# A change to a kernel

A Trainium2 kernel in raw Bass. Each change is traced through the code before it is run; then its result is given, and at the end why.

## The inputs

From the reference program:

~~~python
kernel_name = 'mk_seq_preln_d2_jaxref_r8_b7c2e4'
~~~

The reference program's inputs, by name, type and shape:

~~~text
L0_attn_x: float32 [8, 1024, 128]
L0_attn_Wq: float32 [256, 128]
L0_attn_Wkv_down: float32 [64, 128]
L0_attn_Wk_up: float32 [256, 64]
L0_attn_Wv_up: float32 [256, 64]
L0_attn_Wo: float32 [128, 256]
L0_ffn_gate_w: float32 [14, 128]
L0_ffn_w1: float32 [14, 128, 256]
L0_ffn_b1: float32 [14, 256]
L0_ffn_w2: float32 [14, 256, 128]
L0_ffn_b2: float32 [14, 128]
L1_attn_Wq: float32 [128, 128]
L1_attn_Wk: float32 [128, 128]
L1_attn_Wv: float32 [128, 128]
L1_attn_Wo: float32 [128, 128]
L1_ffn_router_w: float32 [8, 128]
L1_ffn_W1: float32 [8, 128, 512]
L1_ffn_b1: float32 [8, 512]
L1_ffn_W2: float32 [8, 512, 128]
L1_ffn_b2: float32 [8, 128]
~~~

## The kernel

This version passes the check below. Parts that the changes do not touch are left out, as marked.

~~~python
from contextlib import ExitStack
import concourse.bass as bass
from concourse import mybir
F32 = mybir.dt.float32
BF16 = mybir.dt.bfloat16
F16 = mybir.dt.float16
I32 = mybir.dt.int32
U32 = mybir.dt.uint32
ALU = mybir.AluOpType
ACT = mybir.ActivationFunctionType
AX = mybir.AxisListType
P = 128
B, T, D = 8, 1024, 128
NTOK = B * T
TILES = NTOK // P
G = 4
GT = G * P
GROUPS = TILES // G
H0, DH0, LR = 8, 32, 64
HW0 = H0 * DH0
UNITS = B * H0
KT = T // P
# ... lines 23 to 28 left out
E0, F0 = 14, 256
E1, F1 = 8, 512
BT = 256
REGION = NTOK + BT
# ... lines 33 to 76 left out
def project(nc, c, X, x_in, w, q2, k2, v0, ESCALE):
    with ExitStack() as ctx:
        def sb(name, shape, dt=F32):
            return ctx.enter_context(nc.sbuf_tensor(name, shape, dt))
# ... lines 81 to 92 left out
        p_xT = ctx.enter_context(nc.psum_tensor("pj_pxT", [P, GT], F32))
        p_lat = ctx.enter_context(nc.psum_tensor("pj_plat", [P, GT], F32))
        p_qk = ctx.enter_context(nc.psum_tensor("pj_pqk", [P, 4, GT], F32))
        p_v = ctx.enter_context(nc.psum_tensor("pj_pv", [P, G, HW0], F32))
# ... lines 97 to 105 left out
        def after(g, n=1):
# ... lines 107 to 111 left out
        def from_first(eng, sem, value):
            if not (isinstance(value, int) and value <= 0):
                eng.wait_ge(sem, value)
# ... lines 115 to 155 left out
        def _(pe):
            def turn(g):
# ... lines 158 to 160 left out
                for t in range(G):
                    mm = nc.tensor.transpose(p_xT[:, t * P:(t + 1) * P], xn[:, t, :], c["ident"][:, :])
                mm.then_inc(pxT_d, 1)
            def iteration(g):
                n = number(g)
                if exists(g):
# ... lines 167 to 170 left out
                    for cc in range(2):
                        mm = nc.tensor.matmul(p_qk[:, cc, :], wq[:, cc * P:(cc + 1) * P], xT[:, :], start=True, stop=True)
# ... lines 173 to 175 left out
                    for cc in range(2):
                        mm = nc.tensor.matmul(p_qk[:, 2 + cc, :], wku[:, cc * P:(cc + 1) * P], lat[:, :], start=True, stop=True)
# ... lines 178 to 180 left out
                if exists(g):
                    from_first(pe, v_d, n)
                    for t in range(G):
                        mm = nc.tensor.matmul(p_v[:, t, :], lat[:, t * P:(t + 1) * P], wvu[:, :], start=True, stop=True)
# ... lines 185 to 188 left out
            nc.tensor.matmul(norms[:, 0:HW0 + LR], c["ones"][:, :], squares[:, 0:HW0 + LR], start=True, stop=True)
            nc.tensor.matmul(norms[:, 512:512 + HW0], c["ones"][0:LR, :], squares[0:LR, HW0 + LR:2 * HW0 + LR],
                             start=True, stop=True).then_inc(norms_d, 1)
# ... lines 192 to 196 left out
        def _(act):
# ... lines 198 to 202 left out
            def normalise(g):
# ... lines 204 to 206 left out
                for t in range(G):
                    last = nc.scalar.activation(xn[:, t, :], x_of(g)[:, t, :], ACT.Identity,
# ... lines 209 to 231 left out
        def _(dve):
            def moments(g):
                n = number(g)
                apart(dve, x_arrived[g[1]], (g[0] + 1) * 16, passed)
                for t in range(G):
                    last = nc.vector.bn_stats(stats[:, t, :], x_of(g)[:, t, :])
                last.then_inc(stats_d, 1)
                apart(dve, stats_d, 2 * n + 1, passed)
                for t in range(G):
                    last = nc.vector.bn_aggr(mv[:, t, :], stats[:, t, :])
# ... lines 242 to 265 left out
            def bounds():
# ... lines 267 to 269 left out
                nc.vector.tensor_reduce(bound[:, 1:2], norms[:, 512:512 + HW0], AX.X, ALU.max).then_inc(bounds_d, 1)
                nc.vector.tensor_reduce(bound[:, 2:3], norms[:, HW0:HW0 + LR], AX.X, ALU.add).then_inc(bounds_d, 1)
# ... lines 272 to 277 left out
                def step(ins):
                    n[0] += 1
                    ins.then_inc(bounds_d, 1)
                    dve.wait_ge(bounds_d, n[0])
# ... lines 282 to 290 left out
            def iteration(g):
# ... lines 292 to 298 left out
                if exists(g):
# ... lines 300 to 303 left out
                    nc.vector.tensor_copy(vs[:, :, half * G:(half + 1) * G, :].rearrange("p h k d -> p k h d"),
                                          p_v[:, :, :].rearrange("p k (h d) -> p k h d", h=H0)).then_inc(v_d, 1)
# ... lines 306 to 314 left out
RING = SCORES + 1
SCORE_BANKS = tuple(i % 3 for i in range(SLOTS * SCORES - 4)) + (0, 1, 0, 2)
MAX_BANKS = tuple(i % 2 for i in range(SLOTS * RING))
POOL_SUMS = (1, 2, 3, 4)
def last_use(banks, i):
    return next(d for d in range(1, len(banks)) if banks[i - d] == banks[i])
def attend(nc, c, X, GATE, SLOT, tabs, q2, k2, v0, o0, inv0, xs, xn0, W0, w, ESCALE):
    with ExitStack() as ctx:
        def sb(name, shape, dt=F32):
            return ctx.enter_context(nc.sbuf_tensor(name, shape, dt))
        sem = semaphores(ctx, nc, "at", True)
        KA, KB = 3 * DH0, 3 * DH0 + 2
        Q = T // 4
# ... lines 328 to 340 left out
        p_o = [ctx.enter_context(nc.psum_tensor(f"p_o{i}", [P, 2, Q], F32)) for i in range(2)]
# ... lines 342 to 346 left out
        (ones_d, max_scores, max_read, max_row, max_T, max_parts, max_hi_d, max_in, scores,
         probs_d, pv_d, sum_p_d, den_d, od_d, inv_d, o_d, passed) = (
            sem(f"{n}") for n in ("ones", "max_scores", "max_read", "max_row", "max_T",
                                     "max_parts", "max_hi_d", "max_in", "scores", "probs", "pv",
                                     "sum_p", "den", "od", "inv", "o", "passed"))
        ST, NX, FIRST = KT, 3, 12
        wo, wg, oT = sb("r_wo", [P, 2, D]), sb("r_wg", [P, E0]), [sb(f"r_oT{i}", [P, 2, GT]) for i in range(2)]
        xn = [[sb(f"r_xn{i}{j}", [P, G, D]) for j in range(2)] for i in range(NX)]
# ... lines 355 to 377 stand in the diff
        rows_out = [sem(f"rows_out{i}") for i in range(NX)]
        kept = [sem(f"kept{i}") for i in range(NX)]
        PV0, O0, OD0, INV0, DEN0, SP0, ONE = SLOTS * KT, SLOTS, 2, 2, 3, len(POOL_SUMS) + 1, 1
        LOADS, LAST = 5, UNITS - 1
        block = ctx.enter_context(nc.Block())
        def from_first(eng, sem, value):
            if value > 0:
                eng.wait_ge(sem, value)
        def group_of(T_, g):
            return T_[:, g * GT:(g + 1) * GT].rearrange("p (t d) -> p t d", t=G)
        def sequence(gap, piece):
            b, rest = divmod(gap - FIRST - piece, H0)
            return b if rest == 0 and 0 <= b < B else None
        @block.sync
        def _(sp):
            def load(u):
# ... lines 394 to 398 left out
                sp.dma_start(qa[s][0:2 * DH0, :], parts(q2, slice(0, 1)).broadcast_to([DH0, 2, T])).then_inc(operands_in[s], 16)
# ... lines 400 to 422 left out
            def spread_inverses(u):
                apart(sp, inv_stored, ONE + (u + 1) * 16, passed)
                apart(sp, o_d, O0 + u - 1, passed)
                sp.dma_start(inv[u % 2][:, :], inv0[u:u + 1].rearrange("o (j q) -> (o j) q", j=4).unsqueeze(1)
                             .broadcast_to([4, DH0, Q])).then_inc(inv_in[u % 2], 16)
# ... lines 428 to 436 left out
            def keep_rows(b):
                apart(sp, xn_d, 2 * b + 2, passed)
                for i in range(2):
                    sp.dma_start(xn0[:, (2 * b + i) * GT:(2 * b + i + 1) * GT],
                                 xn[b % NX][i][:, :, :].rearrange("p t d -> p (t d)")).then_inc(kept[b % NX], 16)
# ... lines 442 to 453 left out
            sp.dma_start(W0[:, :, W:W + D], w["b2"].unsqueeze(0).broadcast_to([P, E0, D])).then_inc(weights_in, 16)
            load(SLOTS)
            sp.wait_ge(zeros_d, 1)
# ... lines 457 to 481 left out
            sp.wait_ge(tabs_d, 1 + TAIL_STEPS)
            zero_tails(sp, xs, lambda e: zeros[:, :, :], tabs, range(0, E0 // 2), E0, tails_out[0])
            sp.wait_ge(weights_in, (E0 + 4) * 16)
            sp.wait_ge(surplus_out, surplus_of(2, E0) * 16)
            for i in range(NX):
                sp.wait_ge(kept[i], len(range(i, B, NX)) * 32)
            sp.wait_ge(tails_out[0], E0 // 2 * 16)
        @block.gpsimd
        def _(pool):
            def normalise(u):
                pool.wait_ge(inv_in[u % 2], ONE + (u // 2 + 1) * 16)
# ... lines 493 to 503 stand in the diff
            def head(u):
                i = u % 2
                pool.wait_ge(den_d, DEN0 + u - 1)
# ... lines 507 to 519 left out
            nc.gpsimd.memset(zeros[:, :, :], 0.0).then_inc(zeros_d, 1)
            pool.wait_ge(zeros_d, 1)
            pool.sem_inc(sum_p_d, SP0)
            pool.sem_inc(o_d, O0)
            for u in range(UNITS):
# ... lines 525 to 531 stand in the diff
                pool.wait_ge(rows_out[i], len(range(i, B, NX)) * ST * 2 * 16)
        def max_place(s, n):
            return s * RING + (n if n < TURN else n + 1)
        def max_bank(s, n):
# ... lines 536 to 543 left out
        def _(pe):
            def max_bank_read(u, place):
                at = place % RING - last_use(MAX_BANKS, place)
                ago, at = (1, at + RING) if at < 0 else (0, at)
# ... lines 548 to 550 left out
                elif u >= ago:
                    pe.wait_ge(max_read, (u - ago) * SCORES + (at if at < TURN else at - 1) + 1)
            def max_half(u, n):
# ... lines 554 to 557 left out
                for j in range(4):
                    mm = nc.tensor.matmul(max_bank(s, n)[j * DH0:(j + 1) * DH0, :],
# ... lines 560 to 562 left out
                mm.then_inc(max_scores, 1)
# ... lines 564 to 568 left out
                nc.tensor.matmul(turn_bank(s)[0:KT, 0:P], rowmax[:, :], c["ident"][:, :], start=True, stop=True,
                                 tile_position=(0, 0)).then_inc(max_T, 1)
            def score(u, k, h):
# ... lines 572 to 578 left out
                for j in range(4):
                    cols = slice(k * P + j * DH0, k * P + (j + 1) * DH0)
                    mm = nc.tensor.matmul(score_bank(s, k, h)[j * DH0:(j + 1) * DH0, :], ka[s][:, cols], qa[s][:, q],
                                          start=True, stop=True, tile_position=(0, j * DH0))
                mm.then_inc(scores, 1)
            def spread(u, col, lhs, rhs, start, stop):
                for j in range(4):
                    mm = nc.tensor.matmul(p_o[u % 2][j * DH0:(j + 1) * DH0, col, :], lhs, rhs[:, j * Q:(j + 1) * Q],
# ... lines 587 to 593 left out
            def denominators(u):
                pe.wait_ge(sum_p_d, SP0 + (u + 1) * len(POOL_SUMS))
                spread(u, 1, c["ones"][:, 0:DH0], sum_p[u % 2], False, False)
                for k in range(len(POOL_SUMS) + 1, KT):
                    last = spread(u, 1, c["ones"][:, 0:DH0], probs[k], False, k == KT - 1)
                last.then_inc(den_d, 1)
            def key_tile(u, k):
                nxt = (u, k + 2) if k + 2 < KT else (u + 1, k + 2 - KT)
                for h in range(2):
                    if nxt[0] < UNITS:
                        score(*nxt, h)
                    if u + 2 < UNITS:
                        max_half(u + 2, 2 * k + h)
                values(u, k)
            def attention(b, i):
                pe.wait_ge(oT_in[i], (b + 1) * 32)
                if i:
                    pe.wait_ge(x_d, 2 * b + 1)
                else:
# ... lines 613 to 618 stand in the diff
                                              start=(cc == 0), stop=(cc == 1))
                mm.then_inc(y_d, 1)
            def turn(b, i):
                pe.wait_ge(xn_d, 2 * b + i + 1)
                if i:
                    pe.wait_ge(shift_d, 2 * b + 1)
# ... lines 625 to 630 stand in the diff
            def logits(b, i):
                pe.wait_ge(xT_d, 2 * b + i + 1)
                for t in range(G):
                    mm = nc.tensor.matmul(gate_ps[:, t, :], xT[:, t * P:(t + 1) * P], wg[:, :], start=True, stop=True)
                mm.then_inc(gate_d, 1)
            def ranks(b):
                pe.wait_ge(shift_d, 2 * b + 2)
# ... lines 638 to 646 stand in the diff
                    logits(b, 0)
                b = sequence(gap, 6)
                if b is not None:
                    logits(b, 1)
            def behind(gap):
                b = sequence(gap, 0)
                if b == 0:
                    pe.wait_ge(weights_in, (E0 + 4) * 16)
                if b is not None:
                    attention(b, 0)
                b = sequence(gap, 1)
                if b is not None:
                    attention(b, 1)
                b = sequence(gap, 4)
                if b is not None:
                    turn(b, 0)
# ... lines 663 to 669 stand in the diff
            pe.sem_inc(den_d, DEN0)
            pe.wait_ge(ones_d, SLOTS)
            for n in range(SCORES):
                max_half(0, n)
# ... lines 674 to 694 left out
            turn(B - 2, 0)
            logits(B - 2, 0)
            turn(B - 2, 1)
            logits(B - 2, 1)
            ranks(B - 2)
            for i in range(2):
                attention(B - 1, i)
            for i in range(2):
# ... lines 703 to 711 stand in the diff
                act.wait_ge(den_d, DEN0 + u + 1)
                act.wait_ge(o_d, O0 + u - SLOTS + 1)
                nc.scalar.copy(od[u % SLOTS][:, :, :], p_o[u % 2][:, :, :]).then_inc(od_d, 1)
# ... lines 715 to 717 left out
            def normalise(b, i, t):
                if t == 0:
                    act.wait_ge(rstd_d, 2 * b + 2)
                    from_first(act, rows_out[b % NX], b // NX * ST * 2 * 16)
                    from_first(act, kept[b % NX], b // NX * 32)
                ins = nc.scalar.activation(xn[b % NX][i][:, t, :], group_of(X, 2 * b + i)[:, t, :], ACT.Identity,
# ... lines 724 to 726 left out
            def copy_turned(b, i):
                act.wait_ge(pxT_d, 2 * b + i + 1)
                nc.scalar.copy(xT[:, :], p_r[:, :]).then_inc(xT_d, 1)
# ... lines 730 to 735 stand in the diff
                    if b is not None:
                        normalise(b, 0, k - 4)
                else:
                    b = sequence(h, 5)
                    if b is not None:
                        normalise(b, 1, k)
                if k == 6:
                    for i in range(2):
                        b = sequence(h, 5 + i)
                        if b is not None:
                            copy_turned(b, i)
# ... lines 747 to 752 stand in the diff
                    if k == 4:
                        b = sequence(u, 4)
                        if b is not None:
# ... lines 756 to 762 left out
                        act.wait_ge(sum_p_d, SP0 + (u - 1) * len(POOL_SUMS) + 1 + (POOL_SUMS.index(k) if k else 0))
                    for h in range(2):
                        act.wait_ge(scores, u * SCORES + 2 * k + h + 1)
# ... lines 766 to 771 stand in the diff
                    for t in range(G):
                        normalise(b, i, t)
# ... lines 774 to 779 stand in the diff
        @block.vector
        def _(dve):
            def half_max(u, n):
                dve.wait_ge(max_scores, u * SCORES + n + 1)
                nc.vector.reduce_max(halfmax[u % 2][:, n // 2, n % 2:n % 2 + 1], max_bank(u % SLOTS, n)[:, :], AX.X).then_inc(max_read, 1)
            def row_maxima(u):
                dve.wait_ge(max_read, (u + 1) * SCORES)
                nc.vector.reduce_max(rowmax[:, :], halfmax[u % 2][:, :, :], AX.X).then_inc(max_row, 1)
            def split_maxima(u):
# ... lines 789 to 793 left out
                nc.vector.scalar_tensor_tensor(out=max_lo[:, :], in0=turned, scalar=-1.0 / MAX_UNIT,
                                               in1=max_hi[:, :], op0=ALU.mult, op1=ALU.subtract).then_inc(max_parts, 1)
            def invert(u):
                dve.wait_ge(few_in, ONE + (u + 1) * 16)
                nc.vector.reciprocal(few[u % 2][:, :], few[u % 2][:, :]).then_inc(inv_d, 1)
            def add_attention(b, i):
                g = 2 * b + i
                dve.wait_ge(y_d, g + 1)
                nc.vector.tensor_tensor(group_of(X, g), group_of(X, g), y_ps, ALU.add).then_inc(x_d, 1)
                dve.wait_ge(x_d, g + 1)
                for t in range(G):
                    last = nc.vector.bn_stats(stats[:, i * G + t, :], group_of(X, g)[:, t, :])
                last.then_inc(stats_d, 1)
                dve.wait_ge(stats_d, 2 * g + 1)
                for t in range(G):
                    last = nc.vector.bn_aggr(mv[:, i * G + t, :], stats[:, i * G + t, :])
                last.then_inc(stats_d, 1)
# ... lines 811 to 814 left out
            def scales(b):
                dve.wait_ge(root_d, b + 1)
                nc.vector.reciprocal(rstd[:, :], rstd[:, :]).then_inc(rstd_d, 1)
# ... lines 818 to 820 left out
            def shift_logits(b, i):
                g = 2 * b + i
                dve.wait_ge(gate_d, g + 1)
                nc.vector.tensor_reduce(top[:, :], gate_ps, AX.X, ALU.max).then_inc(top_d, 1)
                dve.wait_ge(top_d, g + 1)
                nc.vector.tensor_tensor(prob[:, i * G:(i + 1) * G, :], gate_ps, top[:, :].unsqueeze(2).broadcast_to([P, G, E0]),
                                        ALU.subtract).then_inc(shift_d, 1)
            def best_two(b):
                dve.wait_ge(exp_d, b + 1)
                nc.vector.tensor_reduce(total[:, :], prob[:, :, :], AX.X, ALU.add).then_inc(choice, 1)
# ... lines 831 to 839 stand in the diff
            def find_experts(b):
                dve.wait_ge(choice, 4 * b + 4)
# ... lines 842 to 886 stand in the diff
                    shift_logits(b, 0)
                b = sequence(gap, 6)
                if b is not None:
                    shift_logits(b, 1)
                b = sequence(gap, 8)
                if b is not None:
                    find_experts(b)
                b = sequence(gap, 1)
                if b is not None:
                    add_attention(b, 0)
                b = sequence(gap, 2)
                if b is not None:
# ... lines 899 to 914 stand in the diff
            def segment(u):
                if u + 1 < UNITS:
                    row_maxima(u + 1)
                for n in range(SCORES):
                    if n == TURN:
                        if u + 1 < UNITS:
                            split_maxima(u + 1)
                        if u >= 2:
                            invert(u - 2)
                        route(u - 1)
                    if u + 2 < UNITS:
# ... lines 926 to 933 stand in the diff
            for n in range(SCORES):
                if n == TURN:
                    split_maxima(0)
                half_max(1, n)
            for u in range(UNITS):
# ... lines 939 to 941 left out
            apart(dve, den_d, DEN0 + UNITS, passed)
            dve.wait_ge(o_d, O0 + UNITS - 2)
            nc.vector.reciprocal(inv[end][:, :], p_o[end][:, 1, :]).then_inc(last_inv, 1)
# ... lines 945 to 954 stand in the diff
                        add_attention(b, i)
                    scales(b)
                for i in range(2):
# ... lines 958 to 974 stand in the diff
        ins.then_inc(done, 1)
        n[0] += 1
        dve.wait_ge(done, n[0])
    R = NTOK // BT
    region = tabs["region"]
    step(nc.vector.tensor_scalar(region[:, :], c["iota"][:, 0:experts], float(REGION), None, ALU.mult))
    step(nc.vector.tensor_tensor(tabs["tail"][:, :], region[:, :], count, ALU.add))
    cmp, used, upto, zero = tabs["cmp"], tabs["used"], tabs["upto"], tabs["zero"]
    ge, past, first, live = tabs["ge"], tabs["past"], tabs["first"], tabs["live"]
    step(nc.vector.memset(zero[:, :], 0.0))
    step(nc.vector.tensor_scalar(cmp[:, 0:R], c["iota"][:, 0:R], float(BT), None, ALU.mult))
# ... lines 986 to 991 left out
    shape = [P, blocks, experts]
    step(nc.vector.tensor_tensor(je, c["iota"][:, 0:blocks].unsqueeze(2).broadcast_to(shape),
                                 upto[:, :].unsqueeze(1).broadcast_to(shape), ALU.is_ge))
# ... lines 995 to 997 left out
    step(nc.vector.tensor_tensor(first[:, :], c["iota"][:, 0:blocks], first[:, :], ALU.subtract))
    step(nc.vector.tensor_scalar(first[:, :], first[:, :], float(BT), None, ALU.mult))
    step(nc.vector.tensor_scalar(live[:, :], past[:, :], float(REGION), None, ALU.mult))
    step(nc.vector.tensor_tensor(tabs["row"][:, :], first[:, :], live[:, :], ALU.add))
    step(nc.vector.tensor_scalar(tabs["expert"][:, :], past[:, :], float(experts - 1), None, ALU.min))
def find_rows(nc, dve, tabs, experts, SLOT, done):
    def step(n, ins):
        ins.then_inc(done, 1)
        dve.wait_ge(done, n)
    region, used, upto = tabs["region"], tabs["used"], tabs["upto"]
    slotf, over, jump = tabs["slotf"], tabs["over"], tabs["jump"]
    shape = [P, slotf.shape[1], experts - 1]
    step(1, nc.vector.tensor_tensor(upto[:, :], upto[:, :], used[:, :], ALU.subtract))
# ... lines 1011 to 1023 stand in the diff
    wide = {"cmp": 128, "region": experts, "used": experts, "upto": experts, "zero": experts, "past": blocks, "first": blocks,
            "ge": max(blocks, NTOK // BT) * experts, "live": blocks, "jump": experts - 1, "slotf": slots,
            "moved": slots}
    tabs = {n: ctx.enter_context(nc.sbuf_tensor(f"{name}_{n}", [P, w], F32)) for n, w in wide.items()}
    tabs["over"] = ctx.enter_context(nc.sbuf_tensor(f"{name}_over", [P, slots, experts - 1], F32))
    for n, w in (("row", blocks), ("expert", blocks), ("tail", experts)):
        tabs[n] = ctx.enter_context(nc.sbuf_tensor(f"{name}_{n}", [P, w], I32))
    return tabs
# ... lines 1032 to 1039 left out
def experts(nc, c, name, odd, E, F, act_fn, tabs, blocks, surplus, weights, xs, ys, named, kept=()):
    with ExitStack() as ctx:
        def sb(n, shape, dt=F32):
            return ctx.enter_context(nc.sbuf_tensor(f"{name}_{n}", shape, dt))
        sem = semaphores(ctx, nc, name, odd)
        def ps(n, shape):
            return ctx.enter_context(nc.psum_tensor(f"{name}_{n}", shape, F32))
# ... lines 1047 to 1068 left out
        def turn(pe, j, s, q):
            pe.wait_ge(rows_in[s], (q + 1) * 16)
            for t in range(NT):
                mm = nc.tensor.transpose(p_xT[s % 2][:, t * P:(t + 1) * P], xb[s][:, t, 0:D], c["ident"][:, :])
            mm.then_inc(pxT_d, 1)
        def hidden(pe, j, s, q):
            pe.wait_ge(taken, j + 1)
            pe.wait_ge(xT_d, j + 1)
            for f in range(NF):
                mm = nc.tensor.matmul(p_h[s % 2][:, f, :], w1[s][:, f * P:(f + 1) * P], xT[s % 2][:, :], start=True, stop=True)
            mm.then_inc(ph_d, 1)
        def outputs(pe, j, s, q):
            pe.wait_ge(h_d, j + 1)
            pe.wait_ge(y_d, Y0 + j - 1)
            for t in range(NT):
                for f in range(NF):
                    mm = nc.tensor.matmul(p_y[s % 2][:, t * P:(t + 1) * P], h[s % 2][:, f, t * P:(t + 1) * P], w2[s][:, f, :],
                                          start=(f == 0), stop=(f == NF - 1))
            mm.then_inc(py_d, 1)
# ... lines 1088 to 1091 left out
        def activate(act, j, s, q):
            act.wait_ge(ph_d, PH0 + j + 1)
            act.wait_ge(py_d, PY0 + j - 1)
            for f in range(NF):
                last = nc.scalar.activation(h[s % 2][:, f, :], p_h[s % 2][:, f, :], act_fn, bias=b1[s][:, f:f + 1])
            last.then_inc(h_d, 1)
        def add_bias(dve, j, s, q):
            apart(dve, sent, SENT0 + j - AHEAD + 1, passed)
            out_of = p_y[s % 2][:, 0:BT].rearrange("p (t d) -> p t d", t=NT)
            if named:
# ... lines 1102 to 1104 left out
                nc.vector.tensor_tensor(y[s][:, :, :], xb[s][:, :, D + 1:2 * D + 1],
                                        b2[s].unsqueeze(1).broadcast_to([P, NT, D]), ALU.add).then_inc(plus_d, 1)
# ... lines 1107 to 1135 left out
            def step(r, k):
                for offset, part in parts:
                    m = k + offset
                    part(eng, r * AHEAD + m, m % AHEAD, r + m // AHEAD)
# ... lines 1140 to 1209 left out
def linear(nc, c, X, XN, GATE, SLOT, BESTP, HOT, W1, w, ys):
    with ExitStack() as ctx:
        def sb(name, shape, dt=F32):
            return ctx.enter_context(nc.sbuf_tensor(f"ln_{name}", shape, dt))
        sem = semaphores(ctx, nc, "ln", True)
        def ps(name, shape):
            return ctx.enter_context(nc.psum_tensor(f"ln_{name}", shape, F32))
        wqkv, wo, wr = sb("wqkv", [P, 3 * D]), sb("wo", [P, D]), sb("wr", [P, E1])
        slot = [sb(f"slot{i}", [P, G * 2], I32) for i in range(2)]
# ... lines 1219 to 1231 left out
        top, total = sb("top", [P, G]), sb("total", [P, G])
        shifted, prob, rank = (sb(n, [P, G, E1]) for n in ("shifted", "prob", "rank"))
# ... lines 1234 to 1238 left out
        S = {n: sem(n) for n in (
            "w_in", "ones", "mask", "x_a", "x_c", "stats_a", "stats_c", "root_a", "root_c",
            "rstd_a", "rstd_c", "xn_a", "xn_c", "pxT_a", "pxT_c", "xT_a", "xT_c", "qkv", "qk", "v", "pqT", "qT",
            "kc", "kv", "st", "raw", "state", "cum", "prev", "prod", "o", "poT", "oT", "y", "kept", "logits", "shift",
            "exp", "passed", "w1_in", "moe", "clip", "den", "num", "sum", "eps", "slots", "gated", "top", "router")}
# ... lines 1244 to 1246 left out
        def after(g, n=1):
# ... lines 1248 to 1252 left out
        def from_first(eng, name, value):
            if not (isinstance(value, int) and value <= 0):
                eng.wait_ge(S[name], value)
# ... lines 1256 to 1282 left out
        def _(pool):
# ... lines 1284 to 1327 left out
            def outer(g, t):
# ... lines 1329 to 1331 left out
                shape = [P, H1, DH1, DH1]
# ... lines 1333 to 1354 left out
        def _(pe):
            def turned(src, done):
                for t in range(G):
                    mm = nc.tensor.transpose(p_T[:, t * P:(t + 1) * P], src[:, t, :], c["ident"][:, :])
# ... lines 1359 to 1375 left out
                nc.tensor.transpose(p_T[:, 0:P], qk[t % 2][:, 0:D], c["ident"][:, :]).then_inc(S["pqT"], 1)
            def sums(g, t):
# ... lines 1378 to 1381 left out
                for a in range(3):
                    z = min(512, KV1 + D - a * 512)
                    mm = nc.tensor.matmul(p_cum[:, a, 0:z], c["tri"][:, :], kv[t % 2][:, a * 512:a * 512 + z],
# ... lines 1385 to 1400 left out
            def output_rows(g):
# ... lines 1402 to 1404 left out
                for t in range(G):
                    mm = nc.tensor.matmul(p_y[:, t, :], oT[:, t * P:(t + 1) * P], wo[:, :], start=True, stop=True)
# ... lines 1407 to 1418 left out
            def router(g):
                n = number(g)
                pe.wait_ge(S["xT_c"], n + 1)
                for t in range(G):
                    mm = nc.tensor.matmul(p_y[:, 0, t * E1:(t + 1) * E1], xT["c"][:, t * P:(t + 1) * P], wr[:, :], start=True, stop=True)
# ... lines 1424 to 1600 left out
                nc.vector.tensor_reduce(top[:, :], logits, AX.X, ALU.max).then_inc(S["top"], 1)
# ... lines 1602 to 1650 left out
            nc.vector.tensor_scalar(order[:, :], c["iota"][:, 0:E1], -1.0, float(E1), ALU.mult, ALU.add).then_inc(S["eps"], 1)
# ... lines 1652 to 1654 left out
def capacity(nc, c, X, XN, BESTP, HOT, tabs, xs):
    with ExitStack() as ctx:
        def sb(name, shape, dt=F32):
            return ctx.enter_context(nc.sbuf_tensor(f"cp_{name}", shape, dt))
        sem = semaphores(ctx, nc, "cp", False)
        ET = [P, E1, TILES]
        p_of, place, tiles_before, reset = (sb(n, ET) for n in ("p_of", "place", "before", "reset"))
        cmp, equal, keep = (sb(n, ET, F16) for n in ("cmp", "equal", "keep"))
        count, level, room, start, zero, first_of = (sb(n, [P, E1]) for n in ("count", "level", "room", "start", "zero", "first_of"))
        SPLIT = P // E1
        PER = NTOK // SPLIT
        own, stri, ones = (sb(n, [P, P], F16) for n in ("own", "stri", "ones"))
        turned, probs, above = sb("turned", [P, E1 // 2, P]), sb("probs", [P, PER]), sb("above", [P, PER])
        trial, rise, base = (sb(n, [P, 1]) for n in ("trial", "rise", "base_"))
        part = sb("part", [P, 1], F16)
        slotf, token = sb("slotf", [P, TILES]), sb("token", [P, TILES])
        R = 4
        xn = [sb(f"xn{s}", [P, G, 2 * D + 1]) for s in range(R)]
        slot = [sb(f"slot{s}", [P, G], I32) for s in range(R)]
        zeros = sb("zeros", [P, E1 + surplus_of(1, E1), BT // P, 2 * D + 1])
        p_count = ctx.enter_context(nc.psum_tensor("cp_p_count", [P, 512], F32))
        p_turned = ctx.enter_context(nc.psum_tensor("cp_p_turned", [P, E1 // 2, P], F32))
# ... lines 1677 to 1679 left out
            sem(n) for n in ("step", "counted", "total", "loop", "ranks", "slots", "copied", "surplus_out", "tails_out", "passed"))
        own_d, hot_d, pturned_d, turned_d, probs_in, tried, level_d, kept_d = (
            sem(n) for n in ("own", "hot", "pturned", "turned", "probs_in", "tried", "level", "kept"))
        tokens_d, sent, masks_d = sem("tokens"), sem("sent"), sem("masks")
        rows_out = [sem(f"rows_out{s}") for s in range(R)]
# ... lines 1685 to 1691 left out
                mm = nc.tensor.transpose(p_turned[:, b, :], p_of[:, 2 * b:2 * b + 2, :].rearrange("p e t -> p (e t)"), c["ident"][:, :])
# ... lines 1693 to 1698 left out
            nc.tensor.matmul(p_count[:, 0:E1], c["ones"][:, :], level[:, :], start=True, stop=True).then_inc(total_d, 1)
            pe.wait_ge(counted, 1)
            nc.tensor.matmul(p_count[:, 0:E1], c["ones"][:, :], count[:, :], start=True, stop=True).then_inc(total_d, 1)
# ... lines 1702 to 1709 left out
            def step(ins):
                n[0] += 1
                ins.then_inc(step_d, 1)
                dve.wait_ge(step_d, n[0])
# ... lines 1714 to 1716 left out
            step(nc.vector.tensor_scalar(start[:, :], c["iota"][:, 0:E1], float(REGION), None, ALU.mult))
# ... lines 1718 to 1823 left out
def program(nc, a, out, upto=99):
    with ExitStack() as ctx:
        def sb(n, shape, dt=F32):
            return ctx.enter_context(nc.sbuf_tensor(n, shape, dt))
        def dram(n, shape, dt=F32):
            return nc.dram_tensor(n, shape, dt, kind="Internal").ap()
        c = {n: sb(f"c_{n}", [P, P]) for n in ("ident", "tri", "stri", "ones", "iota")}
        X = sb("X", [P, TILES * D])
# ... lines 1832 to 1834 left out
        GATE, SLOT = sb("GATE", [P, TILES * 2]), sb("SLOT", [P, TILES * 2], I32)
# ... lines 1836 to 1884 left out
~~~

## The check

Each version is built for the chip and then run in the instruction-level simulator with its race detector on. The run must end, and the outputs must be finite and agree with the reference within bounds. A version can fail by a data race, a semaphore race, a deadlock, NaN or inf, wrong values, a read of memory that it has not written, or a refusal by the build. The simulator fills memory that was never written with NaN and refuses most reads of bytes that still belong to an earlier tile.

## Change 1, to the kernel above

~~~diff
--- before.py
+++ after.py
@@ -355,23 +355,21 @@
         slot = [sb(f"r_slot{i}", [P, ST * 2], I32) for i in range(NX)]
         stats, mv, rstd, shift = sb("r_stats", [P, ST, 6]), sb("r_mv", [P, ST, 2]), sb("r_rstd", [P, ST]), sb("r_shift", [P, ST])
         xT = sb("r_xT", [P, GT])
-        top, total, prob = sb("r_top", [P, G]), sb("r_total", [P, ST]), sb("r_prob", [P, ST, E0])
+        top, total, sums, prob = sb("r_top", [P, G]), sb("r_total", [P, ST]), sb("r_sums", [P, TILES]), sb("r_prob", [P, ST, E0])
         best, at = sb("r_best", [P, ST, 8]), sb("r_at", [P, ST, 8], U32)
-        atf, slotf = sb("r_atf", [P, ST, 2]), sb("r_slotf", [P, ST, 2])
-        hot, both = sb("r_hot", [P, ST, 2, E0]), sb("r_both", [P, ST, E0])
-        seen = sb("r_seen", [P, ST + 1, E0])
-        now, start = sb("r_now", [P, E0]), sb("r_start", [P, E0])
-        place, placed = sb("r_place", [P, ST, E0]), sb("r_placed", [P, ST, 2, E0])
+        hot, both = sb("r_hot", [P, 2, ST, E0]), sb("r_both", [P, ST, E0])
+        now, start, base = sb("r_now", [P, E0]), sb("r_start", [P, E0]), sb("r_base", [P, E0])
+        placed = sb("r_placed", [P, 2, ST, E0])
         zeros = sb("r_zeros", [P, BT // P, D])
         p_r = ctx.enter_context(nc.psum_tensor("p_r", [P, HALF], F32))
         y_ps = p_r[:, :].rearrange("p (t d) -> p t d", t=G)
         gate_ps = p_r[:, 0:G * E0].rearrange("p (t e) -> p t e", e=E0)
-        pos_ps = p_r[:, 0:ST * E0].rearrange("p (t e) -> p t e", e=E0)
+        pos_ps = p_r[:, 0:(ST + 1) * E0].rearrange("p (t e) -> p t e", e=E0)
         (y_d, x_d, stats_d, var_d, root_d, rstd_d, xn_d, pxT_d, xT_d, gate_d, top_d, shift_d, exp_d,
-         choice, best_d, hot_d, seen_d, now_d, pos_d, pos_read, places, slot_d, noted, gates_d, count_d, tabs_d, zeros_d, set_d,
+         choice, best_d, hot_d, pos_d, pos_read, base_d, places, slot_d, gates_d, tabs_d, zeros_d, set_d,
          surplus_out, found) = (
             sem(n) for n in ("y", "x", "stats", "var", "root", "rstd", "xn", "pxT", "xT", "gate", "top", "shift", "exp",
-                             "choice", "best", "hot", "seen", "now", "pos", "pos_read", "places", "slot", "noted", "gates", "count",
+                             "choice", "best", "hot", "pos", "pos_read", "base", "places", "slot", "gates",
                              "tabs", "zeros", "set", "surplus_out", "found"))
         tails_out = [sem(f"tails_out{i}") for i in range(2)]
         oT_in = [sem(f"oT_in{i}") for i in range(2)]
@@ -493,11 +491,14 @@
                 pool.wait_ge(o_out[u % 2], ONE + u // 2 * 16)
                 nc.gpsimd.tensor_tensor(ot[u % 2][:, :], od[u % SLOTS][:, 0, :], inv[u % 2][:, :], ALU.mult).then_inc(o_d, 1)
             def scatter(h, half):
-                b = next((m for m in range(B) if 0 <= h - FIRST - 14 - m * H0 < H0), None)
+                b = next((m for m in range(B) if 0 <= h - FIRST - 13 - m * H0 < H0), None)
                 if b is None:
                     return
-                n = 2 * (h - FIRST - 14 - b * H0) + half
+                n = 2 * (h - FIRST - 13 - b * H0) + half
                 i, t, k = n // 8, n // 2 % G, n % 2
+                if n == 0:
+                    pool.wait_ge(places, 2 * b + 2)
+                    nc.gpsimd.tensor_copy(slot[b % NX][:, :], tabs["slotf"][:, b * ST * 2:(b + 1) * ST * 2]).then_inc(slot_d, 1)
                 apart(pool, slot_d, b + 1, passed)
                 pool.indirect_dma_start(xs[:, :], bass.IndirectOffsetOnAxis(ap=slot[b % NX][:, n:n + 1], axis=0),
                                         xn[b % NX][i][:, t, :], None).then_inc(rows_out[b % NX], 16)
@@ -525,7 +526,7 @@
                 head(u)
             for u in range(UNITS - 3, LAST):
                 normalise(u)
-            for h in range(UNITS, FIRST + 14 + B * H0):
+            for h in range(UNITS, FIRST + 13 + B * H0):
                 for half in range(2):
                     scatter(h, half)
             for i in range(NX):
@@ -613,6 +614,7 @@
                     from_first(pe, shift_d, 2 * b)
                 if b == B - 1:
                     pe.wait_ge(pos_read, B - 1)
+                    pe.wait_ge(base_d, B - 1)
                 for t in range(G):
                     for cc in range(2):
                         mm = nc.tensor.matmul(y_ps[:, t, :], oT[i][:, cc, t * P:(t + 1) * P], wo[:, cc, :],
@@ -625,6 +627,7 @@
                 else:
                     pe.wait_ge(x_d, 2 * b + 2)
                     from_first(pe, pos_read, b)
+                    from_first(pe, base_d, b)
                 for t in range(G):
                     mm = nc.tensor.transpose(p_r[:, t * P:(t + 1) * P], xn[b % NX][i][:, t, :], c["ident"][:, :])
                 mm.then_inc(pxT_d, 1)
@@ -638,9 +641,14 @@
                 if b + 1 < B - 1:
                     pe.wait_ge(x_d, 2 * b + 4)
                 pe.wait_ge(hot_d, b + 1)
-                pe.wait_ge(seen_d, (b + 1) * ST)
-                nc.tensor.matmul(pos_ps, c["stri"][:, :], both[:, :, :], start=True, stop=False)
-                nc.tensor.matmul(pos_ps, c["ones"][:, :], seen[:, 0:ST, :], start=False, stop=True).then_inc(pos_d, 1)
+                from_first(pe, base_d, b)
+                nc.tensor.matmul(pos_ps, c["ident"][:, :], base[:, :].unsqueeze(1).broadcast_to([P, ST + 1, E0]),
+                                 start=True, stop=False, skip_group_check=True)
+                nc.tensor.matmul(pos_ps[:, 0:ST, :], c["stri"][:, :], both[:, :, :], start=False, stop=False, skip_group_check=True)
+                for t in range(ST):
+                    mm = nc.tensor.matmul(pos_ps[:, t + 1:ST + 1, :], c["ones"][:, :], both[:, t:t + 1, :].broadcast_to([P, ST - t, E0]),
+                                          start=False, stop=(t == ST - 1), skip_group_check=True)
+                mm.then_inc(pos_d, 1)
             def in_front(gap):
                 b = sequence(gap, 5)
                 if b is not None:
@@ -663,7 +671,7 @@
                 b = sequence(gap, 5)
                 if b is not None:
                     turn(b, 1)
-                b = sequence(gap, 11)
+                b = sequence(gap, 10)
                 if b is not None:
                     ranks(b)
             pe.sem_inc(pv_d, PV0)
@@ -703,9 +711,6 @@
                 turn(B - 1, i)
                 logits(B - 1, i)
             ranks(B - 1)
-            pe.wait_ge(pos_read, B)
-            pe.wait_ge(seen_d, B * ST + 1)
-            nc.tensor.matmul(p_r[:, 0:E0], c["ones"][:, :], seen[:, 0, :], start=True, stop=True).then_inc(count_d, 1)
         @block.scalar
         def _(act):
             def keep_outputs(u):
@@ -730,6 +735,12 @@
             def exponentials(b):
                 act.wait_ge(shift_d, 2 * b + 2)
                 nc.scalar.activation(prob[:, :, :], prob[:, :, :], ACT.Exp).then_inc(exp_d, 1)
+            def keep_bests(b):
+                act.wait_ge(choice, 4 * b + 4)
+                nc.scalar.copy(GATE[:, b * ST * 2:(b + 1) * ST * 2].rearrange("p (t k) -> p t k", k=2), best[:, :, 0:2]).then_inc(gates_d, 1)
+            def keep_base(b):
+                act.wait_ge(pos_read, b + 1)
+                nc.scalar.copy(base[:, :], pos_ps[:, ST, :]).then_inc(base_d, 1)
             def behind_tile(h, k):
                 if k >= 4:
                     b = sequence(h, 4)
@@ -747,6 +758,12 @@
                     b = sequence(h, 7)
                     if b is not None:
                         exponentials(b)
+                    b = sequence(h, 9)
+                    if b is not None:
+                        keep_bests(b)
+                    b = sequence(h, 12)
+                    if b is not None:
+                        keep_base(b)
             act.sem_inc(od_d, OD0)
             for u in range(UNITS):
                 for k in range(KT):
@@ -766,6 +783,7 @@
                         nc.scalar.activation(probs[k][:, h * HALF:(h + 1) * HALF], score_bank(u % SLOTS, k, h)[:, :], ACT.Exp,
                                              scale=ESCALE[:, 0:1]).then_inc(probs_d, 1)
                     behind_tile(u, k)
+            keep_base(B - 3)
             for b in range(B - 2, B):
                 roots(b)
                 for i in range(2):
@@ -774,6 +792,8 @@
                 for i in range(2):
                     copy_turned(b, i)
                 exponentials(b)
+                keep_bests(b)
+                keep_base(b)
             act.wait_ge(tabs_d, 1 + TAIL_STEPS)
             zero_tails(act, xs, lambda e: zeros[:, :, :], tabs, range(E0 // 2, E0), E0, tails_out[1])
             act.wait_ge(tails_out[1], (E0 - E0 // 2) * 16)
@@ -831,9 +851,11 @@
                 dve.wait_ge(choice, 4 * b + 1)
                 nc.vector.reciprocal(total[:, :], total[:, :]).then_inc(choice, 1)
                 dve.wait_ge(choice, 4 * b + 2)
-                nc.vector.tensor_tensor(prob[:, :, :], prob[:, :, :], total[:, :].unsqueeze(2).broadcast_to([P, ST, E0]),
-                                        ALU.mult).then_inc(choice, 1)
+                nc.vector.scalar_tensor_tensor(out=prob[:, :, :], in0=prob[:, :, :], scalar=1.0,
+                                               in1=total[:, :].unsqueeze(2).broadcast_to([P, ST, E0]),
+                                               op0=ALU.mult, op1=ALU.mult).then_inc(choice, 1)
                 dve.wait_ge(choice, 4 * b + 3)
+                from_first(dve, gates_d, b)
                 for t in range(ST):
                     last = nc.vector.max(best[:, t, :], prob[:, t, :])
                 last.then_inc(choice, 1)
@@ -842,45 +864,33 @@
                 for t in range(ST):
                     last = nc.vector.max_index(at[:, t, :], best[:, t, :], prob[:, t, :])
                 last.then_inc(best_d, 1)
-                dve.wait_ge(best_d, 3 * b + 1)
-                nc.vector.tensor_copy(atf[:, :, :], at[:, :, 0:2]).then_inc(best_d, 1)
-                dve.wait_ge(best_d, 3 * b + 2)
-                nc.vector.tensor_tensor(hot[:, :, :, :], c["iota"][:, 0:E0].unsqueeze(1).unsqueeze(1).broadcast_to([P, ST, 2, E0]),
-                                        atf[:, :, :].unsqueeze(3).broadcast_to([P, ST, 2, E0]), ALU.is_equal).then_inc(best_d, 1)
-                dve.wait_ge(best_d, 3 * b + 3)
+                dve.wait_ge(best_d, 2 * b + 1)
+                for k in range(2):
+                    last = nc.vector.scalar_tensor_tensor(out=hot[:, k, :, :], in0=at[:, :, k].unsqueeze(2).broadcast_to([P, ST, E0]), scalar=1.0,
+                                                          in1=c["iota"][:, 0:E0].unsqueeze(1).broadcast_to([P, ST, E0]),
+                                                          op0=ALU.mult, op1=ALU.is_equal)
+                last.then_inc(best_d, 1)
+                dve.wait_ge(best_d, 2 * b + 2)
                 from_first(dve, pos_d, b)
-                nc.vector.tensor_tensor(both[:, :, :], hot[:, :, 0, :], hot[:, :, 1, :], ALU.add).then_inc(hot_d, 1)
-            def count_tiles(b):
-                dve.wait_ge(hot_d, b + 1)
-                from_first(dve, now_d, b)
-                from_first(dve, pos_d, b)
-                nc.vector.tensor_copy(seen[:, 0, :], seen[:, ST, :]).then_inc(seen_d, 1)
-                for t in range(ST - 1):
-                    dve.wait_ge(seen_d, b * ST + t + 1)
-                    nc.vector.tensor_tensor(seen[:, t + 1, :], seen[:, t, :], both[:, t, :], ALU.add).then_inc(seen_d, 1)
-                dve.wait_ge(seen_d, (b + 1) * ST)
-                nc.vector.tensor_tensor(seen[:, ST, :], seen[:, ST - 1, :], both[:, ST - 1, :], ALU.add).then_inc(now_d, 1)
+                nc.vector.scalar_tensor_tensor(out=both[:, :, :], in0=hot[:, 0, :, :], scalar=1.0, in1=hot[:, 1, :, :],
+                                               op0=ALU.mult, op1=ALU.add).then_inc(hot_d, 1)
             def find_slots(b):
                 dve.wait_ge(pos_d, b + 1)
-                nc.vector.tensor_tensor(place[:, :, :], pos_ps, start[:, :].unsqueeze(1).broadcast_to([P, ST, E0]), ALU.add).then_inc(pos_read, 1)
+                nc.vector.tensor_tensor(placed[:, :, :, :], hot[:, :, :, :],
+                                        pos_ps[:, 0:ST, :].unsqueeze(1).broadcast_to([P, 2, ST, E0]), ALU.mult).then_inc(pos_read, 1)
                 dve.wait_ge(pos_read, b + 1)
-                nc.vector.tensor_tensor(placed[:, :, :, :], hot[:, :, :, :], place[:, :, :].unsqueeze(2).broadcast_to([P, ST, 2, E0]),
-                                        ALU.mult).then_inc(places, 1)
-                dve.wait_ge(places, 2 * b + 1)
-                nc.vector.tensor_reduce(slotf[:, :, :], placed[:, :, :, :], AX.X, ALU.add).then_inc(places, 1)
-                dve.wait_ge(places, 2 * b + 2)
-                from_first(dve, rows_out[b % NX], b // NX * ST * 2 * 16)
-                nc.vector.tensor_copy(slot[b % NX][:, :], slotf[:, :, :].rearrange("p t k -> p (t k)")).then_inc(slot_d, 1)
-                nc.vector.tensor_copy(SLOT[:, b * ST * 2:(b + 1) * ST * 2], slotf[:, :, :].rearrange("p t k -> p (t k)")).then_inc(noted, 1)
-            def gates(b):
-                nc.vector.tensor_tensor(total[:, :], best[:, :, 0], best[:, :, 1], ALU.add).then_inc(gates_d, 1)
-                dve.wait_ge(gates_d, 3 * b + 1)
-                nc.vector.tensor_scalar(total[:, :], total[:, :], 1e-10, None, ALU.max).then_inc(gates_d, 1)
-                dve.wait_ge(gates_d, 3 * b + 2)
-                nc.vector.reciprocal(total[:, :], total[:, :]).then_inc(gates_d, 1)
-                dve.wait_ge(gates_d, 3 * b + 3)
-                nc.vector.tensor_tensor(GATE[:, b * ST * 2:(b + 1) * ST * 2].rearrange("p (t k) -> p t k", k=2), best[:, :, 0:2],
-                                        total[:, :].unsqueeze(2).broadcast_to([P, ST, 2]), ALU.mult)
+                nc.vector.tensor_reduce(tabs["slotf"][:, b * ST * 2:(b + 1) * ST * 2].rearrange("p (t k) -> p k t", k=2), placed[:, :, :, :],
+                                        AX.X, ALU.add).then_inc(places, 2)
+            def gates():
+                pairs = GATE[:, :].rearrange("p (t k) -> p t k", k=2)
+                dve.wait_ge(gates_d, B)
+                nc.vector.tensor_tensor(sums[:, :], pairs[:, :, 0], pairs[:, :, 1], ALU.add).then_inc(gates_d, 1)
+                dve.wait_ge(gates_d, B + 1)
+                nc.vector.tensor_scalar(sums[:, :], sums[:, :], 1e-10, None, ALU.max).then_inc(gates_d, 1)
+                dve.wait_ge(gates_d, B + 2)
+                nc.vector.reciprocal(sums[:, :], sums[:, :]).then_inc(gates_d, 1)
+                dve.wait_ge(gates_d, B + 3)
+                nc.vector.tensor_tensor(pairs, pairs, sums[:, :].unsqueeze(2).broadcast_to([P, TILES, 2]), ALU.mult)
             def route(gap):
                 b = sequence(gap, 5)
                 if b is not None:
@@ -899,16 +909,10 @@
                     add_attention(b, 1)
                 b = sequence(gap, 11)
                 if b is not None:
-                    count_tiles(b)
+                    find_slots(b)
                 b = sequence(gap, 3)
                 if b is not None:
                     scales(b)
-                b = sequence(gap, 12)
-                if b is not None:
-                    find_slots(b)
-                b = sequence(gap, 13)
-                if b is not None:
-                    gates(b)
                 b = sequence(gap, 7)
                 if b is not None:
                     best_two(b)
@@ -926,8 +930,7 @@
                         half_max(u + 2, n)
             dve.sem_inc(inv_d, INV0)
             nc.vector.tensor_scalar(start[:, :], c["iota"][:, 0:E0], float(REGION), None, ALU.mult).then_inc(set_d, 1)
-            nc.vector.memset(seen[:, :, :], 0.0).then_inc(set_d, 1)
-            dve.wait_ge(set_d, 2)
+            nc.vector.tensor_scalar(base[:, :], c["iota"][:, 0:E0], float(REGION), None, ALU.mult).then_inc(set_d, 1)
             for n in range(SCORES):
                 half_max(0, n)
             row_maxima(0)
@@ -945,10 +948,8 @@
             dve.wait_ge(last_inv, 1)
             dve.wait_ge(o_out[end], ONE + (UNITS // 2 - 1) * 16)
             nc.vector.tensor_tensor(ot[end][:, :], p_o[end][:, 0, :], inv[end][:, :], ALU.mult).then_inc(last_o, 1)
-            count_tiles(B - 3)
+            find_slots(B - 3)
             scales(B - 2)
-            find_slots(B - 3)
-            gates(B - 3)
             for b in range(B - 2, B):
                 if b == B - 1:
                     for i in range(2):
@@ -958,17 +959,16 @@
                     shift_logits(b, i)
                 best_two(b)
                 find_experts(b)
-                count_tiles(b)
                 find_slots(b)
-                gates(b)
-            dve.wait_ge(now_d, B)
-            nc.vector.tensor_copy(seen[:, 0, :], seen[:, ST, :]).then_inc(seen_d, 1)
-            dve.wait_ge(count_d, 1)
-            nc.vector.tensor_copy(now[:, :], p_r[:, 0:E0]).then_inc(tabs_d, 1)
+            dve.wait_ge(set_d, 2)
+            dve.wait_ge(base_d, B)
+            nc.vector.tensor_tensor(now[:, :], base[:, :], start[:, :], ALU.subtract).then_inc(tabs_d, 1)
             dve.wait_ge(tabs_d, 1)
             block_table(nc, dve, c, now[:, :], E0, blocks_of(2, E0), tabs, tabs_d, 1)
-            dve.wait_ge(noted, B)
+            dve.wait_ge(places, 2 * B)
+            dve.wait_ge(slot_d, B)
             find_rows(nc, dve, tabs, E0, SLOT[:, :], found)
+            gates()
 def block_table(nc, dve, c, count, experts, blocks, tabs, done, n0):
     n = [n0]
     def step(ins):
@@ -1011,13 +1011,12 @@
     step(2, nc.vector.scalar_tensor_tensor(out=upto[:, :], in0=upto[:, :], scalar=float(BT), in1=region[:, :],
                                            op0=ALU.mult, op1=ALU.subtract))
     step(3, nc.vector.tensor_tensor(jump[:, :], upto[:, 1:experts], upto[:, 0:experts - 1], ALU.subtract))
-    step(4, nc.vector.tensor_copy(slotf[:, :], SLOT))
-    step(5, nc.vector.tensor_tensor(over[:, :, :], slotf[:, :].unsqueeze(2).broadcast_to(shape),
+    step(4, nc.vector.tensor_tensor(over[:, :, :], slotf[:, :].unsqueeze(2).broadcast_to(shape),
                                     region[:, 1:experts].unsqueeze(1).broadcast_to(shape), ALU.is_ge))
-    step(6, nc.vector.tensor_tensor(over[:, :, :], over[:, :, :], jump[:, :].unsqueeze(1).broadcast_to(shape), ALU.mult))
-    step(7, nc.vector.tensor_reduce(tabs["moved"][:, :], over[:, :, :], AX.X, ALU.add))
-    step(8, nc.vector.tensor_tensor(slotf[:, :], slotf[:, :], tabs["moved"][:, :], ALU.add))
-    step(9, nc.vector.tensor_copy(SLOT, slotf[:, :]))
+    step(5, nc.vector.tensor_tensor(over[:, :, :], over[:, :, :], jump[:, :].unsqueeze(1).broadcast_to(shape), ALU.mult))
+    step(6, nc.vector.tensor_reduce(tabs["moved"][:, :], over[:, :, :], AX.X, ALU.add))
+    step(7, nc.vector.tensor_tensor(slotf[:, :], slotf[:, :], tabs["moved"][:, :], ALU.add))
+    step(8, nc.vector.tensor_copy(SLOT, slotf[:, :]))
 TAIL_STEPS = 2
 def tables(ctx, nc, name, choices, experts):
     blocks, slots = blocks_of(choices, experts), choices * TILES
~~~

### Trace

1. The diff in order.
 - Buffers: adds `sums`, `base`; drops `atf`, `slotf`, `seen`, `place`; reorders `hot` and `placed` to [P,2,ST,E0]; `pos_ps` grows to 9*14 columns. Semaphores `seen`, `now`, `noted`, `count` go, `base` comes.
 - Pool: `scatter` moves from piece 14 to 13 and copies `tabs["slotf"]` into `slot[b % NX]`.
 - PE: waits on `base_d` in `attention`, `turn` and `ranks`; `ranks` becomes ten matmuls, moved from gap 11 to 10; the count matmul goes.
 - ACT: `keep_bests` at h=9, `keep_base` at h=12, plus tail calls.
 - DVE: scalar_tensor_tensor forms, `best_d` two per b, `find_slots` at 11, a single `gates()` at the end, `base` initialised, `set_d` wait moved.
 - `find_rows`: the SLOT to slotf copy goes, leaving eight steps.

2. Names. The tuple is 13 names, then choice, best, hot, pos, pos_read, base, places, slot, gates, tabs, zeros, set, then surplus_out, found. The strings have the same order. `pos_ps` is 126 fp32 columns, 504 bytes, inside one 2 KiB bank.

3. Rank arithmetic. The first matmul writes `base` into 9 slots with start=True. `stri` adds in slots 0..7. For t=0, `both[0]` is added to slots 1..8; t=3 to slots 4..8; t=7 to slot 8 only, shape [P,1,E0]. Slot t holds base + counts of tiles before t + earlier tokens; slot 8 holds the new base. Do the start=False writes really add? The Trainium skill (PSUM page) says a start write sets the bits of its columns, and all 126 were written first, so they add. The largest position is about 13*8448+8192=118016, exact in fp32. The final `base - start` is the count.

4. First use of `base`. DVE writes it with `set_d`, and the immediate wait is removed. Can PE read it too early? `ranks(0)` waits `hot_d` 1, incremented by a far later DVE instruction on that FIFO queue, with many waited DVE results between. DVE's own final use of `start` waits `set_d` 2. Closed.

5. `base` rewritten. `keep_base(b)` waits `pos_read` b+1, whose producer waited `pos_d` b+1, incremented by the last matmul of `ranks(b)`. All reads of the old base are over. `ranks(b+1)` waits `base_d` b+1. ACT reads p_r only after DVE's read has incremented `pos_read`, so the two do not collide in the bank. The next PE writer is `turn(b+1,0)`, with `pos_read` b+1 and `base_d` b+1; for b=6 it is `attention(7,·)`, with both at 7. Closed.

6. `ranks` one gap earlier. Gap 22+8b is also piece 2 of b+1. PE waits `x_d` 2b+4, incremented by `add_attention(b+1,1)` in route of the same gap. Could PE block before DVE gets there? `turn(b,1)` at behind gap 5 already waits `shift_d` 2b+1, made in route gap 5, so that relation is in use, and the x_d producer needs only `attention(b+1,1)` from the previous gap. `hot_d` b+1 comes from gap 8. The y rows are read before p_r is overwritten. `find_slots(b)` at route gap 11 relates to behind gap 10 as `add_attention` at 1 does to `attention` at 0. No cycle.

7. Last loop trips. b=5: `ranks` at gap 62, `find_slots` at 63. DVE's route reaches gap 62, so the explicit `find_slots(B - 3)` is needed and present. On ACT, `keep_bests(5)` is at 61 in the loop and `keep_base(5)` at 64, made explicit. PE's calls of `behind` around the loop's end are left out; whether an explicit `ranks(B - 3)` stands there cannot be read.

8. ACT placement. `keep_base` runs at k=6 of unit 24+8b and needs DVE segment 24+8b, route gap 23+8b. In the same unit at k=4 ACT already waits `rstd_d` from `scales(b+1)`, which now follows `find_slots(b)` in that route. So `pos_read` is already there. PE's `turn(b+1,0)` needs `xn_d` from k=7, after k=6. No cycle.

9. Tail. ACT `keep_base(5)` waits `pos_read` 6, behind DVE's `o_d` wait; the following `normalise(6)` already waited `rstd_d` behind that same wait. Then `keep_base(6)` releases PE `attention(7)`, DVE adds, ACT `roots(7)` follows. It proceeds.

10. Removed wait on `rows_out` before `slot` is overwritten. Can Pool overwrite offsets that a scatter of b-3 still uses? ACT `normalise(b)` waits `rows_out[b % NX]` at b//NX*256, for b=3: 256. Then xn_d, turn, pxT_d, copy_turned, logits, shift, exp, choice, hot_d, pos_d, pos_read, `places` 2b+2, Pool. Every link is a semaphore wait, so the old DMAs are finished.

11. `places`. One tensor_reduce increments by 2; after b it is 2b+2, matching Pool and the final 2B. The Trainium skill's constraint list says compute semaphores go by 1; whether an increment of 2 on an engine instruction is refused is not shown. The count itself agrees. This remains a small risk.

12. Pool copy. For b=0, n=0 at h=25: columns 0..15 of slotf, fp32 to I32, both SBUF, legal for Pool. The DMA waits `slot_d` b+1 through `apart`, which covers the Pool cores. The reduce output "p (t k) -> p k t" stores column 2t+k, and scatter uses n=2*tile+k. The last h is 88, b=7, n=15. DVE step 7 rewrites slotf only after `slot_d` B.

13. Expert choice. `hot[:,k]` compares `at[:,:,k]` (U32, converted on read) times 1.0 with iota; two free dims each. `best_d` is 2b+1, then 2b+2. `hot` for b+1 is written at gap 16+8b, after `find_slots(b)` at 11+8b. `both` is guarded by `pos_d` b. In `placed` only one input is PSUM, as required; its reduce waits `pos_read`.

14. Gates. `keep_bests(b)` waits `choice` 4b+4; the next `max` waits `gates_d` b+1 in its turn. After B copies `gates()` waits B, then its own B+1..B+3. `sums` [P,64] matches `pairs`.

15. `find_rows` without the copy. slotf is filled for all 128 columns by 8 reduces, and `places` 2B is waited. The steps number 1..8 without a hole. `capacity` takes no SLOT argument, and its remaining calls are left out.

16. Weighing. No fault is established. The riskiest new access is Pool's overwrite of `slot[b % NX]` without its own `rows_out` wait; it is closed by `from_first(act, rows_out[b % NX], b // NX * ST * 2 * 16)` and the chain to `places`. The residue is the increment of 2 and the unseen PE loop end. The forecast is a pass.

Verdict before the run: it passes the check (chance of passing: 83 in 100).

### Result

The version passed the check.

## Why change 1 passed

A near version failed with a data race:

~~~text
PsumBankConflict: PSUM bank conflict (core 0): Activation READ(p_r) and the earlier DVE READ(p_r) both use PSUM bank 7, partitions 0-31, and nothing orders them: the earlier instruction is DVE instruction #1865 and engine Activation is only synchronized with DVE instructions through #1864.
Prior Instruction I-26204 : DVE TensorTensor wait:S[at_pos]>=7 out=[dt.float32@r_placed_set:[[224, 128], [1, 224]]] in=[dt.float32@r_hot_set:[[224, 128], [1, 224]], dt.float32@p_r_set:[[512, 128], [0, 2], [1, 112]]] op=AluOpType.mult  update:S[at_pos_read]++1
[cut]
~~~

From that version to this one:

~~~diff
--- before.py
+++ after.py
@@ -740,5 +740,5 @@
                 nc.scalar.copy(GATE[:, b * ST * 2:(b + 1) * ST * 2].rearrange("p (t k) -> p t k", k=2), best[:, :, 0:2]).then_inc(gates_d, 1)
             def keep_base(b):
-                act.wait_ge(pos_d, b + 1)
+                act.wait_ge(pos_read, b + 1)
                 nc.scalar.copy(base[:, :], pos_ps[:, ST, :]).then_inc(base_d, 1)
             def behind_tile(h, k):
@@ -762,5 +762,5 @@
                     if b is not None:
                         keep_bests(b)
-                    b = sequence(h, 11)
+                    b = sequence(h, 12)
                     if b is not None:
                         keep_base(b)
@@ -784,4 +784,5 @@
                                              scale=ESCALE[:, 0:1]).then_inc(probs_d, 1)
                     behind_tile(u, k)
+            keep_base(B - 3)
             for b in range(B - 2, B):
                 roots(b)
~~~

The tightest place is bank 7, where `p_r` lives and where two engines read `pos_ps` after `ranks(b)`. DVE's `find_slots(b)` reads columns 0..111 for `placed`; ACT's `keep_base(b)` reads the last 14. The columns are disjoint, but the Trainium skill's PSUM page counts two engines in one bank and quadrant at the same time as a collision, reads against reads included.

The line that orders them is `act.wait_ge(pos_read, b + 1)`, because `find_slots` increments `pos_read` on its multiply. The near version waited `pos_d`, which only says PE has finished. Its message names exactly this pair: ACT reading `p_r`, and DVE #1865 with `wait:S[at_pos]>=7` (b = 6, in the tail) and `update:S[at_pos_read]++1`, while ACT is synchronized only through #1864.

The stronger wait needs its new placement. `find_slots(b)` sits at route gap 23+8b, issued in DVE segment 24+8b, so `keep_base(b)` moves to ACT unit 24+8b with `sequence(h, 12)`. At unit 23+8b the same wait would likely lock ACT against DVE (not run). For b = 5 that unit is 64, past the loop, hence the explicit `keep_base(B - 3)`. PE then rewrites the bank only after both `pos_read` and `base_d`.

On a chip. No chip run of this version is shown, and a pass in the simulator leaves that open.

The trace in hindsight. The forecast was right. One pair of numbers is off: step 13's "gap 16+8b" and "11+8b" leave out FIRST = 12. The gaps are 28+8b and 23+8b, as step 8 has the latter, and the order it draws from them stands. Step 5 decided it: "ACT reads p_r only after DVE's read has incremented `pos_read`" is the order the near version lacked. Step 8 correctly closes the price of that order with the `rstd_d` wait already in unit 24+8b, and step 7 correctly puts `keep_base(5)` at 64. Recounted and holding: 126 columns in 504 bytes, 118016, 256, last h 88. Step 7 left open whether PE's left-out lines run `ranks(B - 3)`; the run settles that `pos_d` reaches its counts. Step 11's doubt on `then_inc(places, 2)` is settled for the build and simulator only. The closing weighing ranked the `slot` overwrite as riskiest, though the bank shared by ACT and DVE was the place that broke nearby.

To carry over. When a change adds a second engine reading a PSUM tile in the same bank and quadrant, order the two readers against each other and not only against the matmul, even for disjoint columns; then recheck that the stronger wait sits late enough in the waiting engine's schedule.
